# Expert phase: split-float32r down-projection, a single shared gate buffer, token-interleaved gate building, and the arena layout that makes room for them

A Trainium2 kernel in raw Bass, reviewed for correctness before it was run.

## The reference

~~~python
import numpy as np
import jax
import jax.numpy as jnp
def _softmax(x, axis=-1):
    return jax.nn.softmax(x, axis=axis)
def _gelu(x):
    return jax.nn.gelu(x, approximate=True)
def _silu(x):
    return jax.nn.silu(x)
def _sigmoid(x):
    return jax.nn.sigmoid(x)
def _layernorm(x, axis=-1, eps=1e-05):
    m = jnp.mean(x, axis=axis, keepdims=True)
    v = jnp.var(x, axis=axis, keepdims=True)
    return (x - m) / jnp.sqrt(v + eps)
def _scatter_add(tgt, idx, src, axis=0):
    return tgt.at[idx].add(src)
def _segment_sum(src, seg, n):
    return jax.ops.segment_sum(src, seg, n)
kernel_name = 'mk_seq_preln_d1_jaxref_r4_1765f0'
def setup_inputs(seed: int=0):
    np.random.seed(seed)
    _w = jnp.asarray
    def _L0_attn_setup():
        import jax, jax.numpy as jnp
        import numpy as np
        H = 256
        W_CTX = 2
        def _local_attention(x, Wq, bq, Wk, bk, Wv, bv):
            B, S, Hd = x.shape
            Q = x @ Wq + bq
            K = x @ Wk + bk
            V = x @ Wv + bv
            w = W_CTX
            win = 2 * w + 1
            idx = jnp.arange(S)[:, None] + jnp.arange(-w, w + 1)[None, :]
            valid = (idx >= 0) & (idx < S)
            idx_c = jnp.clip(idx, 0, S - 1)
            Kw = K[:, idx_c]
            Vw = V[:, idx_c]
            scores = jnp.einsum('bsh,bswh->bsw', Q, Kw) / jnp.sqrt(jnp.float32(Hd))
            scores = jnp.where(valid[None], scores, -jnp.inf)
            probs = jax.nn.softmax(scores, axis=-1)
            return jnp.einsum('bsw,bswh->bsh', probs, Vw)
        key = jax.random.key(seed)
        ks = jax.random.split(key, 7)
        B, S = (4, 512)
        sd = 1.0 / np.sqrt(H)
        inp = {'sequence_output': jax.random.normal(ks[0], (B, S, H), dtype=jnp.float32), 'Wq': jax.random.uniform(ks[1], (H, H), jnp.float32, -sd, sd), 'bq': jax.random.uniform(ks[2], (H,), jnp.float32, -sd, sd), 'Wk': jax.random.uniform(ks[3], (H, H), jnp.float32, -sd, sd), 'bk': jax.random.uniform(ks[4], (H,), jnp.float32, -sd, sd), 'Wv': jax.random.uniform(ks[5], (H, H), jnp.float32, -sd, sd), 'bv': jax.random.uniform(ks[6], (H,), jnp.float32, -sd, sd)}
        return inp
    _L0_attn_in = _L0_attn_setup()
    def _L0_ffn_setup():
        import jax, jax.numpy as jnp
        import numpy as np
        B, S, H = (2, 256, 256)
        KD, NH, K = (128, 8, 8)
        NE = 16384
        NK = 64
        EPS = 1e-05
        key = jax.random.key(seed)
        ks = jax.random.split(key, 5)
        inputs = jax.random.normal(ks[0], (B, S, H), jnp.float32)
        bn_gamma = jnp.ones((H,), jnp.float32)
        bn_beta = jnp.zeros((H,), jnp.float32)
        w_q = jax.random.normal(ks[1], (2 * NH * KD, H), jnp.float32) * (1.0 / np.sqrt(H))
        keys_p = jax.random.normal(ks[2], (NH, NK, 2, KD), jnp.float32) * 0.02
        lim = float(np.sqrt(6.0 / (NE + H)))
        down = jax.random.uniform(ks[3], (NE, H), jnp.float32, -lim, lim)
        up = jax.random.uniform(ks[4], (NE, H), jnp.float32, -lim, lim)
        return {'inputs': inputs, 'bn_gamma': bn_gamma, 'bn_beta': bn_beta, 'w_q': w_q, 'keys_p': keys_p, 'down': down, 'up': up}
    _L0_ffn_in = _L0_ffn_setup()
    _d = {'L0_attn_sequence_output': _L0_attn_in['sequence_output'], 'L0_attn_Wq': _L0_attn_in['Wq'], 'L0_attn_bq': _L0_attn_in['bq'], 'L0_attn_Wk': _L0_attn_in['Wk'], 'L0_attn_bk': _L0_attn_in['bk'], 'L0_attn_Wv': _L0_attn_in['Wv'], 'L0_attn_bv': _L0_attn_in['bv'], 'L0_ffn_bn_gamma': _L0_ffn_in['bn_gamma'], 'L0_ffn_bn_beta': _L0_ffn_in['bn_beta'], 'L0_ffn_w_q': _L0_ffn_in['w_q'], 'L0_ffn_keys_p': _L0_ffn_in['keys_p'], 'L0_ffn_down': _L0_ffn_in['down'], 'L0_ffn_up': _L0_ffn_in['up']}
    _x0 = _d['L0_attn_sequence_output']
    _d['L0_attn_sequence_output'] = jax.random.normal(jax.random.fold_in(jax.random.key(seed), 1), (2, 4096, 256), dtype=_x0.dtype)
    del _x0
    return _d
def reference(L0_attn_sequence_output, L0_attn_Wq, L0_attn_bq, L0_attn_Wk, L0_attn_bk, L0_attn_Wv, L0_attn_bv, L0_ffn_bn_gamma, L0_ffn_bn_beta, L0_ffn_w_q, L0_ffn_keys_p, L0_ffn_down, L0_ffn_up):
    def _L0_attn_ref(sequence_output, Wq, bq, Wk, bk, Wv, bv):
        import jax, jax.numpy as jnp
        import numpy as np
        H = 256
        W_CTX = 2
        def _local_attention(x, Wq, bq, Wk, bk, Wv, bv):
            B, S, Hd = x.shape
            Q = x @ Wq + bq
            K = x @ Wk + bk
            V = x @ Wv + bv
            w = W_CTX
            win = 2 * w + 1
            idx = jnp.arange(S)[:, None] + jnp.arange(-w, w + 1)[None, :]
            valid = (idx >= 0) & (idx < S)
            idx_c = jnp.clip(idx, 0, S - 1)
            Kw = K[:, idx_c]
            Vw = V[:, idx_c]
            scores = jnp.einsum('bsh,bswh->bsw', Q, Kw) / jnp.sqrt(jnp.float32(Hd))
            scores = jnp.where(valid[None], scores, -jnp.inf)
            probs = jax.nn.softmax(scores, axis=-1)
            return jnp.einsum('bsw,bswh->bsh', probs, Vw)
        return _local_attention(sequence_output, Wq, bq, Wk, bk, Wv, bv)
    def _L0_ffn_ref(inputs, bn_gamma, bn_beta, w_q, keys_p, down, up):
        import jax, jax.numpy as jnp
        import numpy as np
        B, S, H = (2, 256, 256)
        KD, NH, K = (128, 8, 8)
        NE = 16384
        NK = 64
        EPS = 1e-05
        b, s, d = inputs.shape
        x = inputs.reshape(b * s, d)
        mean = x.mean(axis=0)
        var = x.var(axis=0)
        xn = (x - mean) * jax.lax.rsqrt(var + EPS) * bn_gamma + bn_beta
        xn = xn.reshape(b, s, d)
        q = (xn @ w_q.T).reshape(b, s, 2, NH, KD).transpose(2, 0, 1, 3, 4)
        sim = jnp.einsum('pbnhd,hkpd->pbnhk', q, keys_p)
        scores, idx = jax.lax.top_k(sim, K)
        all_scores = (scores[0][..., :, None] + scores[1][..., None, :]).reshape(b, s, NH, K * K)
        all_idx = (idx[0][..., :, None] * NK + idx[1][..., None, :]).reshape(b, s, NH, K * K)
        sc, pk = jax.lax.top_k(all_scores, K)
        indices = jnp.take_along_axis(all_idx, pk, axis=-1)
        wd = down[indices]
        hmid = jnp.einsum('bnd,bnhkd->bnhk', inputs, wd)
        hmid = jax.nn.sigmoid(sc) * jax.nn.gelu(hmid, approximate=False)
        wu = up[indices]
        return jnp.einsum('bnhk,bnhkd->bnd', hmid, wu)
    x = L0_attn_sequence_output
    x = x + _L0_attn_ref(_layernorm(x, axis=-1), L0_attn_Wq, L0_attn_bq, L0_attn_Wk, L0_attn_bk, L0_attn_Wv, L0_attn_bv)
    x = x + _L0_ffn_ref(_layernorm(x, axis=-1), L0_ffn_bn_gamma, L0_ffn_bn_beta, L0_ffn_w_q, L0_ffn_keys_p, L0_ffn_down, L0_ffn_up)
    return x
_drawn_inputs = setup_inputs
def setup_inputs(seed=0):
    import zlib
    import numpy as np
    out = dict(_drawn_inputs(seed))
    spreads = {'L0_ffn_bn_gamma': (1.0, 0.6), 'L0_ffn_bn_beta': (0.0, 0.8)}
    factors = {'L0_attn_bq': 8.0,
     'L0_attn_bk': 8.0,
     'L0_ffn_w_q': 8.0,
     'L0_ffn_keys_p': 8.0,
     'L0_ffn_down': 8.0,
     'L0_ffn_up': 8.0}
    for name, (base, spread) in spreads.items():
        noise = np.random.default_rng([zlib.crc32(name.encode()), seed]).standard_normal(out[name].shape)
        drawn = base * np.exp(spread * noise) if base else spread * noise
        out[name] = jnp.asarray(drawn.astype(out[name].dtype))
    for name, factor in factors.items():
        out[name] = (out[name] * factor).astype(out[name].dtype)
    return out
~~~

## The kernel before

This version passed the check below.

Parts that the change does not touch are left out, as marked.

~~~python
import concourse.bass as bass
from concourse import mybir
from contextlib import ExitStack
def window_attention_peer_kernel(
    nc: bass.Bass,
    x: bass.AP,
    wq_t: bass.AP,
    bq: bass.AP,
    wk_t: bass.AP,
    bk: bass.AP,
    wv: bass.AP,
    bv: bass.AP,
    gamma: bass.AP,
    beta: bass.AP,
    w_query: bass.AP,
    keys_t: bass.AP,
    down_t: bass.AP,
    up_c: bass.AP,
    out: bass.AP,
):
    f32 = mybir.dt.float32
    u32 = mybir.dt.uint32
    bf16 = mybir.dt.bfloat16
    ALU = mybir.AluOpType
    ACT = mybir.ActivationFunctionType
    AX = mybir.AxisListType
    P = 128
    NB, S, H = x.shape
    HC = H // P
    W = 2
    QS = P - 2 * W
    STEPS = (S - P) // QS + 1
    assert (STEPS - 1) * QS + P == S
    SCALE = float(H) ** -0.5
    EPS = 1e-5
    FAR = -1.0e30
    NH = 8
    K = 8
    NK = keys_t.shape[2]
    UNITS = 2 * NH
    TOKENS = NB * S
    TILES = TOKENS // P
    GT = 2 * P
    GROUPS = TOKENS // GT
    SEL = NH * K
    CH = NK * NK // P
    HK = NK // 2
    ST = 16
    CS, PS = CH // ST, P // ST
    TS = ST // 2
    ctx = ExitStack()
    with ctx:
        def sb(name, shape, dt=f32):
            return ctx.enter_context(nc.sbuf_tensor(name, shape, dt))
        def sem(name):
            return ctx.enter_context(nc.semaphore(name))
        x_s = x.rearrange("b s d -> s b d")
        x2_d = nc.dram_tensor("x2_scratch", (NB, S, H), f32, kind="Internal").ap()
        ln2_d = nc.dram_tensor("ln2_scratch", (NB, S, H), f32, kind="Internal").ap()
# ... lines 60 to 70 left out
        ones = sb("ones", [P, P])
        c_sb = sb("c_sb", [P, HC])
        bqk = sb("bqk", [P, HC])
        bqk_sb = sb("bqk_sb", [P, 1])
        bq_sb = sb("bq_sb", [P, HC])
        bk_sb = sb("bk_sb", [P, HC])
        gamma_sb = sb("gamma_sb", [P, HC])
        beta_sb = sb("beta_sb", [P, HC])
        fold = sb("fold", [P, HC, UNITS * NK])
        arena = sb("arena", [P, 4, CH * H])
        down = arena[:, 0, :].rearrange("p (k c e) -> p k c e", k=HC, c=CH)
        up = arena[:, 1, :].rearrange("p (c d) -> p c d", c=CH)
        gates = [arena[:, 2 + i, :].rearrange("p (c t) -> p c t", c=CH) for i in range(2)]
        wquery_sb = arena[:, 1, 0:UNITS * H].rearrange("p (u d) -> p u d", u=UNITS)
        keys_sb = arena[:, 1, UNITS * H:UNITS * (H + NK)].rearrange("p (u k) -> p u k", u=UNITS)
        flat = arena[:, 2:4, :].rearrange("p a b -> p (a b)")
        spot = [0]
        def shared(*dims):
            n = 1
            for d in dims:
                n *= d
            v = flat[:, spot[0]:spot[0] + n]
            spot[0] += n
            assert spot[0] <= 2 * CH * H
            names = "abcd"[:len(dims)]
            if len(dims) == 1:
                return v
            return v.rearrange(f"p ({' '.join(names)}) -> p {' '.join(names)}",
                               **{c: d for c, d in zip(names, dims)})
        a_sb = shared(HC, H)
        wvu_sb = shared(HC, H + 1)
        bv_sb = shared(H)
        wqT_sb = shared(HC, H)
        wkT_sb = shared(HC, H)
        xa = [shared(NB, H) for _ in range(2)]
        xr = [shared(NB, H) for _ in range(2)]
        ln = shared(NB, H)
        lnT = shared(HC, NB, P)
        gT = shared(HC, NB * P)
        vu = [shared(NB, H + 1) for _ in range(2)]
        sm = shared(NB, P)
        pr = shared(NB, P)
        prT = shared(NB, P)
        x2 = [shared(NB, H) for _ in range(2)]
        ln2 = [shared(NB, H) for _ in range(2)]
        sq = shared(NB, H)
        acc_mid = shared(2, NB * H)
        acc_edge = shared(3, 2, H)
        bst = sb("bst", [P, 4, 6])
        mv = sb("mv", [P, 4, 2])
        veps = sb("veps", [P, 4])
        rstd = sb("rstd", [P, 4])
        root_a = sb("root_a", [P, 4])
        root_b = sb("root_b", [P, 4])
        nmax = sb("nmax", [P, NB])
        rsum = [sb(f"rsum{i}", [P, NB]) for i in range(2)]
        rcp = sb("rcp", [P, NB])
        bs = sb("bs", [P, 9, HC])
        mean, ex2, msq, bvar, inv, bs_a, bs_b, factor, shift = (bs[:, n, :] for n in range(9))
        lnb = [sb(f"lnb{i}", [P, 2, H]) for i in range(2)]
        lnr = sb("lnr", [P, 2, H])
        lnbT = sb("lnbT", [P, HC, P])
        lnT2 = [sb(f"lnT2{i}", [P, HC, GT]) for i in range(2)]
        xres = [sb(f"xres{i}", [P, 2, H]) for i in range(2)]
        top = sb("top", [P, UNITS, K])
        topi = sb("topi", [P, UNITS, K], u32)
        pair = sb("pair", [P, NH, K * K])
        best = sb("best", [P, NH, K])
        besti = sb("besti", [P, SEL], u32)
        pos = sb("pos", [P, 2, SEL], u32)
        hot = sb("hot", [P, 2, SEL, K])
        part = sb("part", [P, 2, SEL])
        upper = sb("upper", [P, SEL])
        codes = sb("codes", [P, 3, 2, SEL])
        codesT = [sb(f"codesT{i}", [P, 2, P // 2], bf16) for i in range(2)]
        gateT = [sb(f"gateT{i}", [P, P // 2]) for i in range(2)]
        rest = sb("rest", [P, P // 2])
        gate3 = [sb(f"gate3{i}", [P, 3, P // 2], bf16) for i in range(2)]
        rows_hot = [sb(f"rows_hot{i}", [P, P, PS], bf16) for i in range(2)]
        cols_hot = [sb(f"cols_hot{i}", [P, 2 * HK, PS], bf16) for i in range(2)]
        cols_gate = [sb(f"cols_gate{i}", [P, 3, 2 * HK, PS], bf16) for i in range(2)]
        gel = [sb(f"gel{i}", [P, CS, GT]) for i in range(2)]
        wgt = [sb(f"wgt{i}", [P, CS, GT]) for i in range(2)]
        bank = [ctx.enter_context(nc.psum_tensor(f"bank{i}", [P, 512], f32)) for i in range(8)]
# ... lines 155 to 163 left out
        ps_bqk = bank[2][:, 0:1]
        ps_fold = [bank[7], bank[7], bank[1], bank[3]]
        ps_stat = [[bank[2], bank[4]], [bank[5], bank[7]]]
        ps_bt = bank[0][:, 0:HC * P].rearrange("p (c t) -> p c t", c=HC)
        ps_ct = bank[0][:, 0:3 * P].rearrange("p (a t) -> p a t", a=3)
        ps_sim = [bank[1], bank[2]]
        ps_hid = [bank[3], bank[4]]
        ps_gate = [bank[5], bank[6]]
        ps_y = bank[7][:, :].rearrange("p (u d) -> p u d", u=2)
        weights_in = sem("weights_in")
        fold_in = sem("fold_in")
        xa_in = [sem(f"xa_in{i}") for i in range(2)]
        xr_in = [sem(f"xr_in{i}") for i in range(2)]
        x2_out = [sem(f"x2_out{i}") for i in range(2)]
        ln2_out = [sem(f"ln2_out{i}") for i in range(2)]
        lnb_in = [sem(f"lnb_in{i}") for i in range(2)]
        xres_in = [sem(f"xres_in{i}") for i in range(2)]
        lnr_in = sem("lnr_in")
        down_in = sem("down_in")
        up_in = sem("up_in")
        out_done = [sem(f"out_done{i}") for i in range(2)]
        const_step = sem("const_step")
        const_ready = sem("const_ready")
        mv_set = sem("mv_set")
        xa_seen = sem("xa_seen")
        x2_seen = sem("x2_seen")
        mv_ready = sem("mv_ready")
        veps_ready = sem("veps_ready")
# ... lines 192 to 236 left out
        part_ready = sem("part_ready")
        upper_ready = sem("upper_ready")
        codes_ready = sem("codes_ready")
        tanh_ready = sem("tanh_ready")
        ct_done = sem("ct_done")
        ct_read = sem("ct_read")
        split_step = sem("split_step")
        rt_done = sem("rt_done")
        rt_read = sem("rt_read")
        hits_ready = sem("hits_ready")
        cols_ready = sem("cols_ready")
        gate_done = sem("gate_done")
        gate_read = sem("gate_read")
        hid_done = sem("hid_done")
        gel_ready = sem("gel_ready")
        wgt_ready = sem("wgt_ready")
        y_done = sem("y_done")
        y_added = sem("y_added")
        block = ctx.enter_context(nc.Block())
        def known(i):
            return isinstance(i, int)
        def is_step(i):
            return not known(i) or 0 <= i < STEPS
        def is_group(g):
            return not known(g) or 0 <= g < GROUPS
        def wait(eng, s, value):
# ... lines 263 to 268 left out
        def kept_rows(n):
            edge = known(n)
            return (0 if edge and n == 0 else W), (P if edge and n == STEPS - 1 else P - W)
        def rounds(eng, first, last, body, regular_from, regular_to):
            for i in range(first, regular_from):
                body(i // 2, i % 2)
# ... lines 275 to 279 left out
        A_FROM, A_TO = 4, 29
        CODES_AT = (TS + 1, 1)
        INPUT_AT = (TS + 3, TS + 5)
        SPLIT_AT = (TS + 2, 2)
        KEYS_AT, PAIRS_AT, NAMES_AT, TANH_AT = (2, 4), 5, 7, 6
        B_FROM, B_TO = 2, 27
        @block.sync
        def _(sp):
            def weights():
                for dst, src in ((wqT_sb, wq_t), (wkT_sb, wk_t), (wvu_sb[:, :, 0:H], wv)):
                    sp.dma_start(dst, src.rearrange("(c p) n -> p c n", p=P)).then_inc(weights_in, 16)
                for dst, src in ((bq_sb, bq), (bk_sb, bk), (gamma_sb, gamma), (beta_sb, beta)):
                    sp.dma_start(dst[:, :], src.rearrange("(c p) -> p c", p=P),
                                 allow_slow_non_contiguous=True).then_inc(weights_in, 16)
                sp.dma_start(bv_sb[:, :], bv.rearrange("(a n) -> a n", a=1).broadcast_to([P, H])).then_inc(weights_in, 16)
            def attention(half, par):
                i = 2 * half + par
                if is_step(i + 2):
# ... lines 298 to 307 left out
                if is_step(i - 2):
                    n = i - 2
                    lo, hi = kept_rows(n)
                    wait(sp, x2_ready, n + 1)
                    sp.dma_start(x2_s[bass.ds(QS * n + lo, hi - lo), :, :], x2[par][lo:hi]).then_inc(x2_out[par], 16)
            attention(-1, 0)
            weights()
            attention(-1, 1)
            sp.dma_start(wquery_sb, w_query.rearrange("(u p) n -> p u n", p=P)).then_inc(fold_in, 16)
            sp.dma_start(keys_sb, keys_t).then_inc(fold_in, 16)
            for i in range(2):
                attention(0, i)
            sp.dma_start(down, down_t.rearrange("(k p) (c e) -> p k c e", p=P, c=CH)).then_inc(down_in, 16)
            rounds(sp, 2, STEPS + 3, attention, 6, A_TO)
            def load_choices(g, par):
                wait(sp, bt_done, 2 * (g - 1))
                sp.dma_start(lnb[par][:, :, :], ln2_t[bass.ds(GT * g, GT), :].rearrange("(u p) d -> p u d", p=P)
                             ).then_inc(lnb_in[par], 16)
            sp.wait_ge(ln2_out[0], 32)
            sp.wait_ge(ln2_out[1], 16)
            load_choices(0, 0)
            sp.wait_ge(fold_done, 4)
            sp.dma_start(up, up_c.rearrange("(c p) d -> p c d", p=P)).then_inc(up_in, 16)
            for par in range(2):
                n = (STEPS + 1 - par) // 2
                sp.wait_ge(x2_out[par], 16 * n)
                sp.wait_ge(ln2_out[par], 16 * n)
            def experts(half, par):
                r = 2 * half + par
                if is_group(r + 3) and not (known(r) and r < -2):
                    load_choices(r + 3, 1 - par)
                if is_group(r + 2):
                    wait(sp, rt_done, 2 * (r + 2))
                    sp.dma_start(lnr[:, :, :], ln2_t[bass.ds(GT * (r + 2), GT), :].rearrange("(u p) d -> p u d", p=P)
                                 ).then_inc(lnr_in, 16)
                if is_group(r - 1):
                    wait(sp, y_added, r)
                    sp.dma_start(out_t[bass.ds(GT * (r - 1), GT), :].rearrange("(u p) d -> p u d", p=P),
                                 xres[1 - par][:, :, :]).then_inc(out_done[1 - par], 16)
                if is_group(r + 1):
# ... lines 348 to 354 left out
        def _(pool):
# ... lines 356 to 382 left out
            pool.wait_ge(weights_in, 16 * 8)
            def attention(half, par):
                i = 2 * half + par
                if is_step(i - 1):
# ... lines 387 to 396 left out
                if known(n) and n == 0:
                    g.tensor_tensor(acc_edge[:, 0, 0, :], l2[:, 0:H], l2[:, H:2 * H], ALU.add).then_inc(stats_added, 1)
                    g.tensor_tensor(sq_f, l2, l2, ALU.mult).then_inc(sq_ready, 1)
                    wait(pool, sq_ready, 1)
                    g.tensor_tensor(acc_edge[:, 0, 1, :], sq_f[:, 0:H], sq_f[:, H:2 * H], ALU.add).then_inc(stats_added, 1)
                elif known(n) and n == 1:
                    g.tensor_copy(acc_mid[:, 0, :], l2).then_inc(stats_added, 1)
                    g.tensor_tensor(acc_mid[:, 1, :], l2, l2, ALU.mult).then_inc(stats_added, 1)
                else:
                    wait(pool, stats_added, 2 * n)
                    g.tensor_tensor(sq_f, l2, l2, ALU.mult).then_inc(sq_ready, 1)
                    g.tensor_tensor(acc_mid[:, 0, :], acc_mid[:, 0, :], l2, ALU.add).then_inc(stats_added, 1)
                    wait(pool, sq_ready, n)
                    g.tensor_tensor(acc_mid[:, 1, :], acc_mid[:, 1, :], sq_f, ALU.add).then_inc(stats_added, 1)
            rounds(pool, 1, STEPS + 1, attention, 6, A_TO)
            def build(half, par):
                r = 2 * half + par
                for s_ in range(ST):
# ... lines 415 to 426 left out
                    g.tensor_tensor(cols_gate[s_ % 2][:, :, :, :], cols_hot[s_ % 2][:, :, :].unsqueeze(1).broadcast_to(shape),
                                    gate3[u][:, :, j:j + PS].unsqueeze(2).broadcast_to(shape),
                                    ALU.mult).then_inc(cols_ready, 1)
            def split_gates(n, u):
                wait(pool, cols_ready, TS * (n - 1))
                wait_apart(pool, ct_read, n + 1)
                g.tensor_copy(gate3[u][:, 0, :], gateT[u][:, :]).then_inc(split_step, 1)
                wait(pool, split_step, 4 * n + 1)
                g.tensor_tensor(rest[:, :], gateT[u][:, :], gate3[u][:, 0, :], ALU.subtract).then_inc(split_step, 1)
                wait_apart(pool, split_step, 4 * n + 2)
                g.tensor_copy(gate3[u][:, 1, :], rest[:, :]).then_inc(split_step, 1)
                wait(pool, split_step, 4 * n + 3)
                g.tensor_tensor(gate3[u][:, 2, :], rest[:, :], gate3[u][:, 1, :], ALU.subtract).then_inc(split_step, 1)
            rounds(pool, -2, GROUPS - 2, build, B_FROM, B_TO)
        @block.tensor
        def _(pe):
# ... lines 443 to 460 left out
            def fold_keys(n):
# ... lines 462 to 466 left out
                for u in range(u0, u0 + NH):
                    last = mm(ps_fold[n][:, (u - u0) * NK:(u - u0 + 1) * NK], wquery_sb[:, u, c * P:(c + 1) * P],
                              keys_sb[:, u, :], start=True, stop=True)
                last.then_inc(fold_done, 1)
            def transposes(n):
                wait(pe, ln_ready, n + 1)
# ... lines 473 to 475 left out
                last.then_inc(t_done, 1)
            def attention(half, par):
                i = 2 * half + par
                if is_step(i):
# ... lines 480 to 524 left out
            rounds(pe, 0, STEPS, attention, A_FROM, A_TO)
            def column_sums(cols, kind, at, start, stop):
                for s in range(2):
                    for c in range(HC):
# ... lines 529 to 533 left out
            column_sums(lambda s: acc_edge[:, 0, s, :], 0, 0, True, False)
            pe.wait_ge(stats_added, 2 * (STEPS - 2))
            for b in range(NB):
                column_sums(lambda s: acc_mid[:, s, :], 2, b * H, False, False)
            pe.wait_ge(last_added, 1)
            column_sums(lambda s: acc_edge[:, 1, s, :], 2, 0, False, False)
            pe.wait_ge(last_added, 2)
            column_sums(lambda s: acc_edge[:, 2, s, :], 1, 0, False, True).then_inc(stat_done, 1)
            fold_keys(3)
            def choice_input(half, par, u):
                r = 2 * half + par
                n = 2 * (r + 2) + u
                if u == 0:
                    wait(pe, rt_read, 2 * (r + 1))
                    if known(r) and r == -1:
                        pe.wait_ge(ct_read, 1)
                    wait(pe, lnb_in[par], 16 * (half + 2))
                else:
                    wait(pe, ct_read, n - 1)
                for c in range(HC):
                    last = nc.tensor.transpose(ps_bt[:, c, :], lnb[par][:, u, c * P:(c + 1) * P], ident[:, :])
                last.then_inc(bt_done, 1)
            def choice_scores(n):
                wait(pe, bt_read, n + 1)
                wait(pe, topi_ready, UNITS * n)
                if known(n) and n == 0:
                    pe.wait_ge(fold_copied, 4)
                for m in range(2):
                    for c in range(HC):
                        last = mm(ps_sim[m][:, :], lnbT[:, c, :], fold[:, c, m * 512:(m + 1) * 512],
                                  start=(c == 0), stop=(c == HC - 1))
                    last.then_inc(sim_done, 1)
            def turn_codes(n):
                wait(pe, codes_ready, n + 1)
                wait(pe, tanh_ready, n + 1)
                wait(pe, bt_read, n + 2 if not known(n) else min(n + 2, TILES))
                if known(n) and n == TILES - 1:
                    pe.wait_ge(rt_read, TILES - 2)
                for a_ in range(3):
                    last = nc.tensor.transpose(ps_ct[:, a_, :], codes[:, a_, :, :].rearrange("p d s -> p (d s)"), ident[:, :])
                last.then_inc(ct_done, 1)
            def product_input(half, par, u):
                r = 2 * half + par
                n = 2 * (r + 1) + u
                if u == 0:
                    wait(pe, ct_read, n + 3 if not known(n) else min(n + 3, TILES))
                    wait(pe, lnr_in, 16 * (r + 2))
                else:
                    wait(pe, rt_read, n)
                for c in range(HC):
                    last = nc.tensor.transpose(ps_bt[:, c, :], lnr[:, u, c * P:(c + 1) * P], ident[:, :])
                last.then_inc(rt_done, 1)
            def add_up(r, s_):
                wait(pe, wgt_ready, ST * r + s_ + 1)
                if s_ == 0:
                    wait(pe, y_added, r)
                    if known(r) and r == 0:
                        pe.wait_ge(up_in, 16)
                for c in range(CS):
                    for u in range(2):
# ... lines 594 to 597 left out
            def experts(half, par):
                r = 2 * half + par
                for s_ in range(ST):
# ... lines 601 to 603 left out
                    if is_group(r + 2) and s_ % TS == 1:
                        choice_scores(2 * (r + 2) + u)
                    if is_group(r + 1) and s_ == CODES_AT[1]:
                        turn_codes(2 * (r + 1) + 1)
                    if is_group(r + 2) and s_ == CODES_AT[0]:
                        turn_codes(2 * (r + 2))
                    if is_group(r + 1) and s_ in INPUT_AT:
                        product_input(half, par, INPUT_AT.index(s_))
                    if is_group(r):
                        d = ST * r + s_
                        if s_ == 0:
                            wait(pe, rt_read, 2 * (r + 1))
                            if known(r) and r == 0:
                                pe.wait_ge(down_in, 16)
                        wait(pe, gel_ready, d - 1)
                        for c in range(CS):
                            for k in range(HC):
                                last = mm(ps_hid[s_ % 2][:, c * GT:(c + 1) * GT], down[:, k, CS * s_ + c, :],
                                          lnT2[par][:, k, :], start=(k == 0), stop=(k == HC - 1))
                        last.then_inc(hid_done, 1)
                    if is_group(r + 1):
                        q = ST * (r + 1) + s_
                        wait(pe, hits_ready, q + 1)
                        wait(pe, cols_ready, q + 1)
                        wait(pe, gate_read, q - 1)
                        for j in range(PS):
                            for m in range(3):
                                last = mm(ps_gate[s_ % 2][:, j * 2 * HK:(j + 1) * 2 * HK], rows_hot[s_ % 2][:, :, j],
                                          cols_gate[s_ % 2][:, m, :, j], start=(m == 0), stop=(m == 2))
                        last.then_inc(gate_done, 1)
# ... lines 634 to 641 left out
        def _(act):
            a = nc.scalar.activation
            def copy_products():
                act.wait_ge(a_done, 1)
                a(a_sb[:, :, :], ps_w, ACT.Copy, scale=SCALE)
                act.wait_ge(weights_done, 1)
                a(c_sb[:, :], ps_c, ACT.Copy, scale=SCALE)
                a(wvu_sb[:, :, H], ps_u, ACT.Copy, scale=SCALE).then_inc(a_ready, 1)
            def copy_fold(n):
                c, u0 = n // 2, NH * (n % 2)
                act.wait_ge(fold_done, n + 1)
                a(fold[:, c, u0 * NK:(u0 + NH) * NK], ps_fold[n][:, :], ACT.Copy).then_inc(fold_copied, 1)
            def attention(half, par):
                i = 2 * half + par
                if is_step(i):
                    wait(act, g_done, i + 1)
                    if known(i) and i == 0:
                        act.wait_ge(a_ready, 1)
                    for m in range(HC):
                        last = a(gT[:, m, :], ps_g[:, m, :], ACT.Identity, bias=c_sb[:, m:m + 1])
                    last.then_inc(g_ready, 1)
                    wait(act, v_done, i + 1)
                    wait(act, o_done, i - 1)
                    for b in range(NB):
                        last = a(vu[par][:, b, :], ps_v[b], ACT.Copy)
                    last.then_inc(v_ready, 1)
                if is_step(i - 1):
                    wait(act, pt_done, i)
                    a(prT, ps_pt, ACT.Copy).then_inc(prT_ready, 1)
                if known(i) and i in (0, 1):
                    copy_fold(i)
                if is_step(i + 1):
                    wait(act, s_done, i + 1)
                    wait(act, t_done, i + 2)
                    a(lnT, ps_t, ACT.Copy).then_inc(lnT_ready, 1)
                if is_step(i):
                    wait(act, nmax_ready, i + 1)
                    for b in range(NB):
                        last = a(pr[:, b, :], sm[:, b, :], ACT.Exp, bias=nmax[:, b:b + 1],
# ... lines 681 to 687 left out
            def experts(half, par):
                r = 2 * half + par
                for s_ in range(ST):
                    u = s_ // TS
                    if is_group(r + 2) and s_ % TS == 0:
                        n = 2 * (r + 2) + u
                        wait(act, bt_done, n + 1)
                        if known(n) and n == 0:
                            act.wait_ge(norm_ready, 1)
                        wait(act, sim_done, 2 * n)
                        for c in range(HC):
                            last = a(lnbT[:, c, :], ps_bt[:, c, :], ACT.Identity,
                                     bias=shift[:, c:c + 1], scale=factor[:, c:c + 1])
                        last.then_inc(bt_read, 1)
                    if is_group(r + 1) and s_ == CODES_AT[1]:
                        copy_codes(2 * (r + 1) + 1, 1)
                    if is_group(r + 2) and s_ == CODES_AT[0]:
                        copy_codes(2 * (r + 2), 0)
                    if is_group(r + 1) and s_ in INPUT_AT:
                        v_ = INPUT_AT.index(s_)
                        wait(act, rt_done, 2 * (r + 1) + v_ + 1)
                        wait(act, hid_done, ST * r)
                        a(lnT2[1 - par][:, :, v_ * P:(v_ + 1) * P], ps_bt, ACT.Copy).then_inc(rt_read, 1)
                    if is_group(r):
                        d = ST * r + s_
                        wait(act, hid_done, d + 1)
                        wait(act, wgt_ready, d - 1)
                        a(gel[s_ % 2][:, :, :].rearrange("p c t -> p (c t)"), ps_hid[s_ % 2][:, :],
                          ACT.Gelu).then_inc(gel_ready, 1)
                    if is_group(r + 1):
                        q, j = ST * (r + 1) + s_, PS * (s_ % TS)
                        wait(act, gate_done, q + 1)
                        if s_ == 0:
                            wait(act, wgt_ready, ST * r)
                            if known(r) and r == -1:
                                act.wait_ge(lnr_in, 16)
                        grid = gates[1 - par].rearrange("p c (u h j) -> p u j h c", u=2, h=2)
                        a(grid[:, u, j:j + PS, :, :],
                          ps_gate[s_ % 2][:, :].rearrange("p (j h c) -> p j h c", j=PS, h=2), ACT.Copy).then_inc(gate_read, 1)
                    if is_group(r + 2) and s_ % TS == TANH_AT:
                        n = 2 * (r + 2) + u
                        wait(act, best_ready, NH * (n + 1))
                        wait(act, ct_done, n)
                        a(codes[:, 2, :, :], best[:, :, :].rearrange("p h k -> p (h k)").unsqueeze(1).broadcast_to([P, 2, SEL]),
                          ACT.Tanh, scale=0.5).then_inc(tanh_ready, 1)
            def copy_codes(n, u):
                wait(act, ct_done, n + 1)
                wait(act, hits_ready, TS * (n - 1))
                wait(act, split_step, 4 * (n - 1))
                hp = P // 2
                for h in range(2):
                    side = slice(h * hp, (h + 1) * hp)
                    a(codesT[u][side, 0:2, :], ps_ct[side, 0:2, side], ACT.Copy)
                    last = a(gateT[u][side, :], ps_ct[side, 2, side], ACT.Identity, bias=1.0)
                last.then_inc(ct_read, 1)
            rounds(act, -2, GROUPS - 1, experts, B_FROM, B_TO)
        @block.vector
        def _(dve):
            v = nc.vector
            v.memset(mv[:, :, :], 1.0).then_inc(mv_set, 1)
            dve.wait_ge(mv_set, 1)
            def root(var, y, sa, sb_, count, base, steps, between=()):
                fill = list(between)
# ... lines 751 to 765 left out
            def last_sums(n, e):
                l2 = ln2[n % 2].rearrange("p b d -> p (b d)")
                sq_f = sq.rearrange("p b d -> p (b d)")
                def squares():
                    dve.wait_ge(stats_added, 2 * (STEPS - 2))
                    dve.wait_ge(ln2_ready, n + 1)
                    dve.wait_ge(last_added, e - 1) if e > 1 else None
                    v.tensor_tensor(sq_f, l2, l2, ALU.mult).then_inc(last_step, 1)
                def sums():
                    v.tensor_tensor(acc_edge[:, e, 0, :], l2[:, 0:H], l2[:, H:2 * H], ALU.add)
# ... lines 776 to 778 left out
                return [squares, sums, sums_of_squares]
            def attention(half, par):
                i = 2 * half + par
                fill = []
# ... lines 783 to 827 left out
                if is_step(i - 3):
                    wait(dve, ln2_out[1 - par], 16 * (half - 2 + par))
                    wait(dve, stats_added, 2 * (i - 4) if not known(i) else 2 * min(i - 4, STEPS - 2))
                    for b in range(NB):
                        last = v.tensor_scalar(ln2[1 - par][:, b, :], x2[1 - par][:, b, :], mv[:, NB + b, 0:1],
# ... lines 833 to 863 left out
            def mask_constant():
                dve.wait_ge(weights_done, 1)
                v.tensor_scalar(bqk_sb[:, :], ps_bqk, SCALE, None, ALU.mult).then_inc(bqk_scaled, 1)
                dve.wait_ge(bqk_scaled, 1)
                v.tensor_scalar(band[:, :], band[:, :], bqk_sb[:, :], None, ALU.add).then_inc(band_ready, 1)
                dve.wait_ge(band_ready, 1)
            ROOT = 7
# ... lines 871 to 873 left out
            dve.wait_ge(weights_in, 16 * 8)
            v.tensor_tensor(bqk[:, :], bq_sb[:, :], bk_sb[:, :], ALU.mult).then_inc(bqk_ready, 1)
            rounds(dve, 0, STEPS + 2, attention, 6, A_TO)
            for f in last_sums(STEPS - 1, 2):
# ... lines 878 to 891 left out
            then(v.tensor_tensor(msq, mean, factor, ALU.mult))
            v.tensor_tensor(shift, beta_sb[:, :], msq, ALU.subtract).then_inc(norm_ready, 1)
            def best_keys(n, p):
                wait_apart(dve, sim_done, 2 * n + p + 1)
                for h in range(NH):
                    v.max(top[:, p * NH + h, :], ps_sim[p][:, h * NK:(h + 1) * NK]).then_inc(top_ready, 1)
                wait_apart(dve, top_ready, UNITS * n + NH * (p + 1))
                for h in range(NH):
                    v.max_index(topi[:, p * NH + h, :], top[:, p * NH + h, :],
                                ps_sim[p][:, h * NK:(h + 1) * NK]).then_inc(topi_ready, 1)
            def own(sem_, value):
                def then(*group):
# ... lines 904 to 906 left out
            def best_pairs(n):
# ... lines 908 to 911 left out
                for h in range(NH):
                    v.max(best[:, h, :], pair[:, h, :]).then_inc(best_ready, 1)
                wait_apart(dve, best_ready, NH * (n + 1))
                own(besti_ready, n + 1)(*[v.max_index(besti[:, K * h:K * (h + 1)], best[:, h, :], pair[:, h, :]) for h in range(NH)])
            def name_experts(n):
# ... lines 917 to 919 left out
                own(hot_ready, n + 1)(
                    v.tensor_tensor(hot[:, :, :, :], pos[:, :, :].unsqueeze(3).broadcast_to([P, 2, SEL, K]),
                                    iota8[:, :].unsqueeze(1).unsqueeze(1).broadcast_to([P, 2, SEL, K]), ALU.is_equal))
                wait(dve, topi_ready, UNITS * (n + 1))
                own(hotv_ready, n + 1)(
                    *[v.tensor_tensor(hot[:, p, :, :].rearrange("p (h k) m -> p h k m", h=NH),
# ... lines 926 to 932 left out
                v.scalar_tensor_tensor(codes[:, 0, :, :], twice[0], float(NK), twice[1], ALU.mult, ALU.add)
                v.scalar_tensor_tensor(codes[:, 1, :, :], twice[0], -float(HK), twice[2], ALU.mult, ALU.add).then_inc(codes_ready, 1)
            def finish(r, half, par):
                wait(dve, y_done, ST * (r + 1))
                wait(dve, xres_in[par], 16 * (half + 1))
                v.tensor_tensor(xres[par][:, :, :], ps_y, xres[par][:, :, :], ALU.add).then_inc(y_added, 1)
# ... lines 939 to 948 left out
            def experts(half, par):
                r = 2 * half + par
                for s_ in range(ST):
                    u = s_ // TS
                    if s_ == 1 and is_group(r - 1):
                        finish(r - 1, half if par else half - 1, 1 - par)
                    g, b = (r + 1, s_ + 1) if s_ < ST - 1 else (r + 2, 0)
                    if is_group(g):
                        one_hots(ST * g + b, 2 * g + b // TS, b)
                    if is_group(r):
                        d = ST * r + s_
                        wait(dve, gel_ready, d + 1)
                        if s_ == 0:
                            wait(dve, gate_read, ST * (r + 1))
                        wait(dve, y_done, d - 1)
                        v.scalar_tensor_tensor(wgt[s_ % 2][:, :, :], gel[s_ % 2][:, :, :], 0.5,
                                               gates[par][:, CS * s_:CS * (s_ + 1), :], ALU.mult, ALU.mult).then_inc(wgt_ready, 1)
                    if is_group(r + 2):
                        n = 2 * (r + 2) + u
                        if s_ % TS in KEYS_AT:
                            best_keys(n, KEYS_AT.index(s_ % TS))
                        if s_ % TS == PAIRS_AT:
                            best_pairs(n)
                        if s_ % TS == NAMES_AT:
                            name_experts(n)
            rounds(dve, -2, GROUPS - 1, experts, B_FROM, B_TO)
            finish(GROUPS - 1, (GROUPS - 1) // 2, 1)
def kernel(L0_attn_sequence_output, L0_attn_Wq, L0_attn_bq, L0_attn_Wk, L0_attn_bk, L0_attn_Wv, L0_attn_bv,
# ... lines 977 to 995 left out
    args = [nc.dram_tensor(n, a.shape, mybir.dt.from_np(a.dtype), kind="ExternalInput").ap()
            for n, a in arrays.items()]
    shape = arrays["x"].shape
    out = nc.dram_tensor("out", shape, mybir.dt.float32, kind="ExternalOutput").ap()
# ... lines 1000 to 1003 left out
~~~

## The change

The hidden-layer matmul is moved from fp32 to three float32r products (hi·hi, hi·lo, lo·hi), with the down weights and layer-normed inputs each split into a rounded part and a remainder. The weights are streamed through the idle `gel` and `wgt` buffers in sixteen pieces while the first gates are built. To pay for the second weight copy, the two gate buffers become one `grid` of 16×16 blocks. Each group's gates go into the blocks the previous group has just released, with the block axes swapping roles every round. Token pairs become neighbours so that each step yields sixteen consecutive tokens, and the 0.5 of the sigmoid moves into the gate copy.

~~~diff
--- before.py
+++ after.py
@@ -20,8 +20,9 @@
 ):
     f32 = mybir.dt.float32
     u32 = mybir.dt.uint32
     bf16 = mybir.dt.bfloat16
+    f32r = mybir.dt.float32r
     ALU = mybir.AluOpType
     ACT = mybir.ActivationFunctionType
     AX = mybir.AxisListType
     P = 128
@@ -76,15 +77,15 @@
         bk_sb = sb("bk_sb", [P, HC])
         gamma_sb = sb("gamma_sb", [P, HC])
         beta_sb = sb("beta_sb", [P, HC])
         fold = sb("fold", [P, HC, UNITS * NK])
-        arena = sb("arena", [P, 4, CH * H])
-        down = arena[:, 0, :].rearrange("p (k c e) -> p k c e", k=HC, c=CH)
-        up = arena[:, 1, :].rearrange("p (c d) -> p c d", c=CH)
-        gates = [arena[:, 2 + i, :].rearrange("p (c t) -> p c t", c=CH) for i in range(2)]
-        wquery_sb = arena[:, 1, 0:UNITS * H].rearrange("p (u d) -> p u d", u=UNITS)
-        keys_sb = arena[:, 1, UNITS * H:UNITS * (H + NK)].rearrange("p (u k) -> p u k", u=UNITS)
-        flat = arena[:, 2:4, :].rearrange("p a b -> p (a b)")
+        down_hi = sb("down_hi", [P, HC * CH * P], f32r)
+        down_lo = sb("down_lo", [P, HC * CH * P], f32r)
+        PIECE = HC * CH * P // ST
+        arena = sb("arena", [P, 2, CH * H])
+        up = arena[:, 0, :].rearrange("p (c d) -> p c d", c=CH)
+        grid = arena[:, 1, :].rearrange("p (a b c t) -> p a b c t", a=ST, b=ST, c=CS)
+        flat = arena[:, :, :].rearrange("p a b -> p (a b)")
         spot = [0]
         def shared(*dims):
             n = 1
             for d in dims:
@@ -96,11 +97,15 @@
             if len(dims) == 1:
                 return v
             return v.rearrange(f"p ({' '.join(names)}) -> p {' '.join(names)}",
                                **{c: d for c, d in zip(names, dims)})
+        hot = sb("hot", [P, 2, SEL, K])
+        pair = sb("pair", [P, NH, K * K])
+        wquery_sb = shared(UNITS, H)
+        keys_sb = shared(UNITS, NK)
         a_sb = shared(HC, H)
         wvu_sb = shared(HC, H + 1)
-        bv_sb = shared(H)
+        bv_sb = sb("bv_sb", [P, H])
         wqT_sb = shared(HC, H)
         wkT_sb = shared(HC, H)
         xa = [shared(NB, H) for _ in range(2)]
         xr = [shared(NB, H) for _ in range(2)]
@@ -112,10 +117,10 @@
         pr = shared(NB, P)
         prT = shared(NB, P)
         x2 = [shared(NB, H) for _ in range(2)]
         ln2 = [shared(NB, H) for _ in range(2)]
-        sq = shared(NB, H)
-        acc_mid = shared(2, NB * H)
+        sq = pair[:, :, :].rearrange("p (b h) k -> p b (h k)", b=NB)
+        acc_mid = hot[:, :, :, :].rearrange("p a s k -> p a (s k)")
         acc_edge = shared(3, 2, H)
         bst = sb("bst", [P, 4, 6])
         mv = sb("mv", [P, 4, 2])
         veps = sb("veps", [P, 4])
@@ -129,17 +134,16 @@
         mean, ex2, msq, bvar, inv, bs_a, bs_b, factor, shift = (bs[:, n, :] for n in range(9))
         lnb = [sb(f"lnb{i}", [P, 2, H]) for i in range(2)]
         lnr = sb("lnr", [P, 2, H])
         lnbT = sb("lnbT", [P, HC, P])
-        lnT2 = [sb(f"lnT2{i}", [P, HC, GT]) for i in range(2)]
+        ln_hi = [sb(f"ln_hi{i}", [P, HC, GT], f32r) for i in range(2)]
+        ln_lo = [sb(f"ln_lo{i}", [P, HC, GT], f32r) for i in range(2)]
         xres = [sb(f"xres{i}", [P, 2, H]) for i in range(2)]
         top = sb("top", [P, UNITS, K])
         topi = sb("topi", [P, UNITS, K], u32)
-        pair = sb("pair", [P, NH, K * K])
         best = sb("best", [P, NH, K])
         besti = sb("besti", [P, SEL], u32)
         pos = sb("pos", [P, 2, SEL], u32)
-        hot = sb("hot", [P, 2, SEL, K])
         part = sb("part", [P, 2, SEL])
         upper = sb("upper", [P, SEL])
         codes = sb("codes", [P, 3, 2, SEL])
         codesT = [sb(f"codesT{i}", [P, 2, P // 2], bf16) for i in range(2)]
@@ -169,8 +173,10 @@
         ps_sim = [bank[1], bank[2]]
         ps_hid = [bank[3], bank[4]]
         ps_gate = [bank[5], bank[6]]
         ps_y = bank[7][:, :].rearrange("p (u d) -> p u d", u=2)
+        piece = [t[:, :, :].rearrange("p c t -> p (c t)") for t in gel + wgt]
+        hi4, lo4 = [t[:, :].rearrange("p (k c e) -> p k c e", k=HC, c=CH) for t in (down_hi, down_lo)]
         weights_in = sem("weights_in")
         fold_in = sem("fold_in")
         xa_in = [sem(f"xa_in{i}") for i in range(2)]
         xr_in = [sem(f"xr_in{i}") for i in range(2)]
@@ -178,9 +184,9 @@
         ln2_out = [sem(f"ln2_out{i}") for i in range(2)]
         lnb_in = [sem(f"lnb_in{i}") for i in range(2)]
         xres_in = [sem(f"xres_in{i}") for i in range(2)]
         lnr_in = sem("lnr_in")
-        down_in = sem("down_in")
+        down_in = [sem(f"down_in{i}") for i in range(4)]
         up_in = sem("up_in")
         out_done = [sem(f"out_done{i}") for i in range(2)]
         const_step = sem("const_step")
         const_ready = sem("const_ready")
@@ -242,8 +248,11 @@
         ct_read = sem("ct_read")
         split_step = sem("split_step")
         rt_done = sem("rt_done")
         rt_read = sem("rt_read")
+        rt_split = sem("rt_split")
+        down_rounded = sem("down_rounded")
+        down_split = sem("down_split")
         hits_ready = sem("hits_ready")
         cols_ready = sem("cols_ready")
         gate_done = sem("gate_done")
         gate_read = sem("gate_read")
@@ -314,27 +323,36 @@
             weights()
             attention(-1, 1)
             sp.dma_start(wquery_sb, w_query.rearrange("(u p) n -> p u n", p=P)).then_inc(fold_in, 16)
             sp.dma_start(keys_sb, keys_t).then_inc(fold_in, 16)
-            for i in range(2):
-                attention(0, i)
-            sp.dma_start(down, down_t.rearrange("(k p) (c e) -> p k c e", p=P, c=CH)).then_inc(down_in, 16)
-            rounds(sp, 2, STEPS + 3, attention, 6, A_TO)
+            rounds(sp, 0, STEPS + 3, attention, 6, A_TO)
+            def load_piece(p_):
+                wait(sp, down_split, p_ - 3)
+                per = CH * P // PIECE
+                k, at = p_ // per, PIECE * (p_ % per)
+                sp.dma_start(piece[p_ % 4], down_t[k * P:(k + 1) * P, at:at + PIECE]).then_inc(down_in[p_ % 4], 16)
             def load_choices(g, par):
                 wait(sp, bt_done, 2 * (g - 1))
                 sp.dma_start(lnb[par][:, :, :], ln2_t[bass.ds(GT * g, GT), :].rearrange("(u p) d -> p u d", p=P)
                              ).then_inc(lnb_in[par], 16)
             sp.wait_ge(ln2_out[0], 32)
             sp.wait_ge(ln2_out[1], 16)
             load_choices(0, 0)
-            sp.wait_ge(fold_done, 4)
-            sp.dma_start(up, up_c.rearrange("(c p) d -> p c d", p=P)).then_inc(up_in, 16)
             for par in range(2):
                 n = (STEPS + 1 - par) // 2
                 sp.wait_ge(x2_out[par], 16 * n)
                 sp.wait_ge(ln2_out[par], 16 * n)
             def experts(half, par):
                 r = 2 * half + par
+                if known(r) and r == -2:
+                    for p_ in range(4):
+                        load_piece(p_)
+                if known(r) and r == -1:
+                    sp.wait_ge(norm_ready, 1)
+                    sp.wait_ge(fold_done, 4)
+                    sp.dma_start(up, up_c.rearrange("(c p) d -> p c d", p=P)).then_inc(up_in, 16)
+                    for p_ in range(4, ST):
+                        load_piece(p_)
                 if is_group(r + 3) and not (known(r) and r < -2):
                     load_choices(r + 3, 1 - par)
                 if is_group(r + 2):
                     wait(sp, rt_done, 2 * (r + 2))
@@ -543,9 +561,9 @@
             def choice_input(half, par, u):
                 r = 2 * half + par
                 n = 2 * (r + 2) + u
                 if u == 0:
-                    wait(pe, rt_read, 2 * (r + 1))
+                    wait(pe, rt_split, 2 * (r + 1))
                     if known(r) and r == -1:
                         pe.wait_ge(ct_read, 1)
                     wait(pe, lnb_in[par], 16 * (half + 2))
                 else:
@@ -567,9 +585,9 @@
                 wait(pe, codes_ready, n + 1)
                 wait(pe, tanh_ready, n + 1)
                 wait(pe, bt_read, n + 2 if not known(n) else min(n + 2, TILES))
                 if known(n) and n == TILES - 1:
-                    pe.wait_ge(rt_read, TILES - 2)
+                    pe.wait_ge(rt_split, TILES - 2)
                 for a_ in range(3):
                     last = nc.tensor.transpose(ps_ct[:, a_, :], codes[:, a_, :, :].rearrange("p d s -> p (d s)"), ident[:, :])
                 last.then_inc(ct_done, 1)
             def product_input(half, par, u):
@@ -578,9 +596,9 @@
                 if u == 0:
                     wait(pe, ct_read, n + 3 if not known(n) else min(n + 3, TILES))
                     wait(pe, lnr_in, 16 * (r + 2))
                 else:
-                    wait(pe, rt_read, n)
+                    wait(pe, rt_split, n)
                 for c in range(HC):
                     last = nc.tensor.transpose(ps_bt[:, c, :], lnr[:, u, c * P:(c + 1) * P], ident[:, :])
                 last.then_inc(rt_done, 1)
             def add_up(r, s_):
@@ -611,16 +629,19 @@
                         product_input(half, par, INPUT_AT.index(s_))
                     if is_group(r):
                         d = ST * r + s_
                         if s_ == 0:
-                            wait(pe, rt_read, 2 * (r + 1))
+                            wait(pe, rt_split, 2 * (r + 1))
                             if known(r) and r == 0:
-                                pe.wait_ge(down_in, 16)
+                                pe.wait_ge(down_split, ST)
                         wait(pe, gel_ready, d - 1)
                         for c in range(CS):
-                            for k in range(HC):
-                                last = mm(ps_hid[s_ % 2][:, c * GT:(c + 1) * GT], down[:, k, CS * s_ + c, :],
-                                          lnT2[par][:, k, :], start=(k == 0), stop=(k == HC - 1))
+                            e = CS * s_ + c
+                            terms = [(w[:, k, e, :], x_[par][:, k, :]) for k in range(HC)
+                                     for w, x_ in ((hi4, ln_hi), (hi4, ln_lo), (lo4, ln_hi))]
+                            for m, (w, x_) in enumerate(terms):
+                                last = mm(ps_hid[s_ % 2][:, c * GT:(c + 1) * GT], w, x_,
+                                          start=(m == 0), stop=(m == len(terms) - 1))
                         last.then_inc(hid_done, 1)
                     if is_group(r + 1):
                         q = ST * (r + 1) + s_
                         wait(pe, hits_ready, q + 1)
@@ -706,9 +727,9 @@
                     if is_group(r + 1) and s_ in INPUT_AT:
                         v_ = INPUT_AT.index(s_)
                         wait(act, rt_done, 2 * (r + 1) + v_ + 1)
                         wait(act, hid_done, ST * r)
-                        a(lnT2[1 - par][:, :, v_ * P:(v_ + 1) * P], ps_bt, ACT.Copy).then_inc(rt_read, 1)
+                        a(ln_hi[1 - par][:, :, v_ * P:(v_ + 1) * P], ps_bt, ACT.Copy).then_inc(rt_read, 1)
                     if is_group(r):
                         d = ST * r + s_
                         wait(act, hid_done, d + 1)
                         wait(act, wgt_ready, d - 1)
@@ -716,15 +737,17 @@
                           ACT.Gelu).then_inc(gel_ready, 1)
                     if is_group(r + 1):
                         q, j = ST * (r + 1) + s_, PS * (s_ % TS)
                         wait(act, gate_done, q + 1)
-                        if s_ == 0:
-                            wait(act, wgt_ready, ST * r)
-                            if known(r) and r == -1:
-                                act.wait_ge(lnr_in, 16)
-                        grid = gates[1 - par].rearrange("p c (u h j) -> p u j h c", u=2, h=2)
-                        a(grid[:, u, j:j + PS, :, :],
-                          ps_gate[s_ % 2][:, :].rearrange("p (j h c) -> p j h c", j=PS, h=2), ACT.Copy).then_inc(gate_read, 1)
+                        if known(r) and r == -1:
+                            act.wait_ge(lnr_in, 16)
+                        wait(act, wgt_ready, ST * r + s_ + 1 if is_group(r) else 0)
+                        blocks = grid[:, s_, :, :, :] if par == 0 else grid[:, :, s_, :, :]
+                        a(blocks.rearrange("p a c t -> p t a c"),
+                          ps_gate[s_ % 2][:, :].rearrange("p (t a c) -> p t a c", a=ST, c=CS), ACT.Copy).then_inc(gate_read, 1)
+                    if known(r) and r == -1:
+                        act.wait_ge(down_in[s_ % 4], 16 * (s_ // 4 + 1))
+                        a(down_hi[:, PIECE * s_:PIECE * (s_ + 1)], piece[s_ % 4], ACT.Copy).then_inc(down_rounded, 1)
                     if is_group(r + 2) and s_ % TS == TANH_AT:
                         n = 2 * (r + 2) + u
                         wait(act, best_ready, NH * (n + 1))
                         wait(act, ct_done, n)
@@ -733,13 +756,12 @@
             def copy_codes(n, u):
                 wait(act, ct_done, n + 1)
                 wait(act, hits_ready, TS * (n - 1))
                 wait(act, split_step, 4 * (n - 1))
-                hp = P // 2
                 for h in range(2):
-                    side = slice(h * hp, (h + 1) * hp)
-                    a(codesT[u][side, 0:2, :], ps_ct[side, 0:2, side], ACT.Copy)
-                    last = a(gateT[u][side, :], ps_ct[side, 2, side], ACT.Identity, bias=1.0)
+                    side = slice(h * (P // 2), (h + 1) * (P // 2))
+                    a(codesT[u][side, :, :], ps_ct[side, 0:2, h:P:2], ACT.Copy)
+                    last = a(gateT[u][side, :], ps_ct[side, 2, h:P:2], ACT.Identity, bias=0.5, scale=0.5)
                 last.then_inc(ct_read, 1)
             rounds(act, -2, GROUPS - 1, experts, B_FROM, B_TO)
         @block.vector
         def _(dve):
@@ -960,10 +982,21 @@
                         wait(dve, gel_ready, d + 1)
                         if s_ == 0:
                             wait(dve, gate_read, ST * (r + 1))
                         wait(dve, y_done, d - 1)
-                        v.scalar_tensor_tensor(wgt[s_ % 2][:, :, :], gel[s_ % 2][:, :, :], 0.5,
-                                               gates[par][:, CS * s_:CS * (s_ + 1), :], ALU.mult, ALU.mult).then_inc(wgt_ready, 1)
+                        blocks = grid[:, :, s_, :, :] if par == 0 else grid[:, s_, :, :, :]
+                        tokens = "p c (b t) -> p c b t"
+                        v.tensor_tensor(wgt[s_ % 2][:, :, :].rearrange(tokens, b=ST), gel[s_ % 2][:, :, :].rearrange(tokens, b=ST),
+                                        blocks.rearrange("p b c t -> p c b t"), ALU.mult).then_inc(wgt_ready, 1)
+                    if is_group(r + 1) and s_ in INPUT_AT:
+                        v_ = INPUT_AT.index(s_)
+                        wait(dve, rt_read, 2 * (r + 1) + v_ + 1)
+                        v.tensor_tensor(ln_lo[1 - par][:, :, v_ * P:(v_ + 1) * P], ps_bt,
+                                        ln_hi[1 - par][:, :, v_ * P:(v_ + 1) * P], ALU.subtract).then_inc(rt_split, 1)
+                    if known(r) and r == -1:
+                        dve.wait_ge(down_rounded, s_ + 1)
+                        v.tensor_tensor(down_lo[:, PIECE * s_:PIECE * (s_ + 1)], piece[s_ % 4],
+                                        down_hi[:, PIECE * s_:PIECE * (s_ + 1)], ALU.subtract).then_inc(down_split, 1)
                     if is_group(r + 2):
                         n = 2 * (r + 2) + u
                         if s_ % TS in KEYS_AT:
                             best_keys(n, KEYS_AT.index(s_ % TS))
~~~

## The check

The check is the build for the chip, then a run in the instruction-level simulator with its race detector on. The run must end, and the outputs must be finite and agree with the reference within bounds. The ways it can end:

A. it passes
B. a data race: two accesses to the same memory (SBUF, PSUM or DRAM) that nothing orders, a PSUM bank conflict among them
C. a semaphore race: a wait that different increments can meet, or an increment or clear that is not ordered with a wait and can change what the wait sees
D. deadlock or hang: instructions wait on each other for ever, whether the build finds the cycle, the simulator stops, or the run times out
E. NaN or inf turns up in an output or on the way
F. wrong values: finite, but they differ from the reference by more than the check allows
G. a read of memory that was never written or still holds another tile's data, or an access out of bounds
H. the build refuses the kernel: no space, an operand or instruction that the hardware rules do not allow, or a check of the builder such as low-precision accumulation
I. the chip stops the program with an error

## The review, before the run

**Space.** The `shared` total is 16134 words against the assert's 16384. It fits because `sq`, `acc_mid` and `bv_sb` moved out. `down_hi`, `down_lo` and the smaller `arena` cost the same 128 KiB as before. The net growth is about 5 KiB per partition, and the visible tensors come to roughly 190 KiB. The SBUF page of the Trainium skill gives about 208 KiB usable.

**Overlays.**
- `up` overwrites `wquery_sb` through most of `xa`. SP waits `norm_ready` (DVE finished with `xa`) and `fold_done` 4 (PE finished with the weights). Safe.
- `grid` overwrites `xr` through `acc_edge`. Act waits `gate_done` and `lnr_in` 16, and that DMA is issued after every `x2_out`/`ln2_out` wait. Safe.
- `hot`/`pair` alias `acc_mid`/`sq`. DVE rewrites them only after `sim_done`, which follows the column sums on PE. Safe.

**Weight pieces.** `PIECE` is 512, which equals CS·GT. The source offset `k`, `at` matches the `(k c e)` layout. Piece p reuses its slot after `down_split` p−3, so piece p−4 has been read by both Act and DVE. SP needs only `down_split` 12 for the last piece, and nothing in steps 0–11 of round −1 needs a later SP load. PE waits `down_split` 16 before the first `hid_done`, so `gel` and `wgt` are not overwritten early. No cycle.

**Bank 0.** DVE now reads `ps_bt` after `rt_read`. Each following PE writer waits `rt_split`: `product_input` u=1, `choice_input` u=0, and the `TILES - 1` case with 62. `ln_hi` and `ln_lo` reuse is covered by `hid_done` ST·r, directly or through `rt_read`. Safe.

**Numerics.** Dropping lo·lo costs little. Sigmoid as 0.5·tanh + 0.5 is right. The even/odd token slices `h:P:2` give token 16·s_ + 2j + h, which matches `(t a c)` with t=16. The float32r operands and the `bias=0.5` immediate are small build risks.

**The grid, which deserves the least trust.** On Act, step s_ is a token block and the surviving axis `a` is the chunk pair:
`blocks = grid[:, s_, :, :, :] if par == 0 else grid[:, :, s_, :, :]`
- Even rounds therefore store at (token, chunk).
- Odd rounds store at (chunk, token).

On DVE, step s_ is the chunk pair and the surviving axis `b` is the token block:
`blocks = grid[:, :, s_, :, :] if par == 0 else grid[:, s_, :, :, :]`
- Even rounds read (token, chunk).
- Odd rounds read (chunk, token).

Act in round r writes group r+1, and DVE reads that group in round r+1, where `par` has flipped. Group 0 is written in round −1 (par 1) at (chunk, token). Round 0 (par 0) then reads `grid[:, :, s_]` as (token, chunk). For chunk pair 3 and token block 5 it fetches block (5, 3), which holds chunk pair 5 of token block 3. Every off-diagonal block is exchanged.

The in-place reuse breaks for the same reason. In round 0 DVE step s_ frees column s_, while Act step s_ overwrites row s_. Row 0 includes blocks (0, 1) to (0, 15), which DVE has not read yet. The wait `ST * r + s_ + 1` only makes sense if both engines use the same slice in a round. Swapping one of the two conditionals would fix both defects.

This is not a race. DVE's read at step s_ precedes Act's write through `wgt_ready`. Act's write at step s_ precedes DVE's read at s_+1, because `gel_ready` for s_+1 comes later in Act's queue. The next round starts behind `gate_read`.

It is not NaN either, since round −1 fills all 256 blocks with finite gates. Nearly every selected expert loses its gate and others gain one. The expert term is a few tenths per element by rough estimate, so the error is far beyond rounding.

Chances: A 3%, B 5%, C 1%, D 2%, E 1%, F 79%, G 1%, H 7%, I 1%.

Forecast: F

## The result

The version gave wrong values.

~~~text
output 0 (2, 4096, 256): relative error 7.387e-01 (under 2e-2 is asked for); farthest at (0, 1238, 236): -2.5666050910949707 for 2.1775708198547363
~~~

## The repair

A later version passed the same check. Against the failing version:

~~~diff
--- before.py
+++ after.py
@@ -735,19 +735,19 @@
                         wait(act, wgt_ready, d - 1)
                         a(gel[s_ % 2][:, :, :].rearrange("p c t -> p (c t)"), ps_hid[s_ % 2][:, :],
                           ACT.Gelu).then_inc(gel_ready, 1)
                     if is_group(r + 1):
                         q, j = ST * (r + 1) + s_, PS * (s_ % TS)
                         wait(act, gate_done, q + 1)
                         if known(r) and r == -1:
                             act.wait_ge(lnr_in, 16)
                         wait(act, wgt_ready, ST * r + s_ + 1 if is_group(r) else 0)
-                        blocks = grid[:, s_, :, :, :] if par == 0 else grid[:, :, s_, :, :]
+                        blocks = grid[:, :, s_, :, :] if par == 0 else grid[:, s_, :, :, :]
                         a(blocks.rearrange("p a c t -> p t a c"),
                           ps_gate[s_ % 2][:, :].rearrange("p (t a c) -> p t a c", a=ST, c=CS), ACT.Copy).then_inc(gate_read, 1)
                     if known(r) and r == -1:
                         act.wait_ge(down_in[s_ % 4], 16 * (s_ // 4 + 1))
                         a(down_hi[:, PIECE * s_:PIECE * (s_ + 1)], piece[s_ % 4], ACT.Copy).then_inc(down_rounded, 1)
                     if is_group(r + 2) and s_ % TS == TANH_AT:
                         n = 2 * (r + 2) + u
                         wait(act, best_ready, NH * (n + 1))
                         wait(act, ct_done, n)
~~~

## Why

The fault is in how the scalar engine picks its slice of the shared `grid`:

`blocks = grid[:, s_, :, :, :] if par == 0 else grid[:, :, s_, :, :]`

In round r this engine stores the gates of group r + 1, and the vector engine reads those of group r. Each uses the `par` of the current round, so a group is written under one parity and read under the other. The vector engine's line is:

`blocks = grid[:, :, s_, :, :] if par == 0 else grid[:, s_, :, :, :]`

On the writing side `s_` is a token block and the free axis `a` is a chunk pair. Even rounds store at (token, chunk) and odd rounds at (chunk, token). On the reading side `s_` is a chunk pair and the free axis `b` is a token block. Even rounds read (token, chunk) and odd rounds read (chunk, token).

Group 0 is written in round −1, where `par` is 1, at (chunk, token). Round 0 reads it as (token, chunk). A read for token block T and chunk pair C therefore gets the gates of token block C and chunk pair T. Only the diagonal is right.

The same line also breaks the in-place reuse. In round 0 the vector engine's step s reads column s. That step's `wgt_ready` then lets the scalar engine write row s with group 1. At step s, rows 0 to s − 1 of the column already hold the next group, which makes 0 + 1 + … + 15 = 120 blocks of 256.

Those 120 blocks sit at the right token and chunk position, but belong to the wrong 256 tokens. Another 120 are exchanged blocks of the right group, and 16 are correct. Odd rounds are the mirror image. `GROUPS` is 8192 / 256 = 32, and nothing is written during the last round, so the last group has 240 exchanged blocks and 16 correct ones.

Every access is ordered. `wait(act, wgt_ready, ST * r + s_ + 1 if is_group(r) else 0)` puts the write after the same step's read. The next step's `gel_ready` comes later in the scalar engine's program than that write. Round −1 fills all 256 blocks, so nothing unwritten is read. The gates are finite but attached to the wrong experts and tokens, which gives a finite output with the reported `relative error 7.387e-01`.

The repair exchanges the two arms of the scalar engine's conditional. Group 0 is then written at (token, chunk) in round −1 and read that way in round 0. Group 1 is written at (chunk, token) in round 0 and read that way in round 1. Within a round both engines now use the same slice `s_`, so the `wgt_ready` wait releases exactly the sixteen blocks that step has consumed.

This cures both defects; the check is not loosened. It is the only changed line. The float32r split, streamed weights, arena overlays, token interleave and moved 0.5 all stand in the version that passed.

The evidence does not divide the measured error between exchanged and overwritten blocks. No run isolates either one.

## On a chip

The chip would also give wrong values, with no error to mark them, because the two engines disagree about the layout of ordered, legal accesses. This rests on the code alone; no chip run is shown.

## The review in hindsight

The forecast was right, for the right reason. The deciding step was to follow one group across the round boundary: "Act in round r writes group r+1, and DVE reads that group in round r+1, where `par` has flipped." Writing each access as (token, chunk) or (chunk, token) then exposed the mismatch. The review also saw that the wait only makes sense when both engines use the same slice in a round. Its proposed fix, "Swapping one of the two conditionals", is the repair that passed.

One statement is too broad. "Every off-diagonal block is exchanged" holds only for the last group. For each earlier group, the overwriting described in the next paragraph of the review replaces 120 of those 240 blocks with gates of the following group before they are read. The two effects were listed side by side and not combined. The example of block (5, 3) does hold, because row 5 is overwritten only after column 3 has been read.

The suspicions about space, overlays, bank 0, the weight pieces and float32r operands were rightly kept low; all that code stands in the passing version.

## What to carry to other kernels

When two buffers become one that alternates layout by parity, follow one item from its write to its read, and write down the meaning of each axis at both ends. If the writer works one round ahead, an item is written under one `par` and read under the other, so the same value of `par` must select opposite layouts on the two sides. Then check separately that, within one round, the slice released at each step is the slice overwritten at that step. Semaphore waits can order every access correctly and still guard the wrong blocks, so a silent race detector says nothing about this.
